# Final-stage residual held in one resident SBUF buffer, and expert-tile destination computation split in two

A Trainium2 kernel in raw Bass, reviewed for correctness before it was run.

## The reference

~~~python
import numpy as np
import jax
import jax.numpy as jnp
def _softmax(x, axis=-1):
    return jax.nn.softmax(x, axis=axis)
def _gelu(x):
    return jax.nn.gelu(x, approximate=True)
def _silu(x):
    return jax.nn.silu(x)
def _sigmoid(x):
    return jax.nn.sigmoid(x)
def _layernorm(x, axis=-1, eps=1e-05):
    m = jnp.mean(x, axis=axis, keepdims=True)
    v = jnp.var(x, axis=axis, keepdims=True)
    return (x - m) / jnp.sqrt(v + eps)
def _scatter_add(tgt, idx, src, axis=0):
    return tgt.at[idx].add(src)
def _segment_sum(src, seg, n):
    return jax.ops.segment_sum(src, seg, n)
kernel_name = 'mk_decoder_postln_d1_seqx_r4_56aba6'
def setup_inputs(seed: int=0):
    np.random.seed(seed)
    _w = jnp.asarray
    def _rec_inputs():
        import jax
        import jax.numpy as jnp
        _rk = jax.random.key(seed)
        x = 7.22e-05 + 1 * jax.random.normal(jax.random.fold_in(_rk, 1), (16, 256, 256), jnp.float32)
        _lenS = 256 - jax.random.randint(jax.random.fold_in(_rk, 7), (16,), 0, max(1, 256 // 4) + 1, jnp.int32)
        _lenS2 = 120 - jax.random.randint(jax.random.fold_in(_rk, 8), (16,), 0, max(1, 120 // 4) + 1, jnp.int32)
        _ctx_1024P = jax.random.normal(jax.random.fold_in(_rk, 11), (16, 16, 256), jnp.float32)
        _ctx_1024c = jax.random.dirichlet(jax.random.fold_in(_rk, 511), 0.3 * jnp.ones((16,), jnp.float32), (16, 120))
        _ctx_1024t = jnp.einsum('bsk,bkd->bsd', _ctx_1024c, _ctx_1024P)
        _ctx_1024t = _ctx_1024t * jax.lax.rsqrt(jnp.mean(jnp.square(_ctx_1024t)) + 1e-12) * 0.953939
        ctx_1024 = -4.77421e-07 + 0.031248 * (_ctx_1024t + 0.3 * jax.random.normal(jax.random.fold_in(_rk, 611), (16, 120, 256), jnp.float32))
        return (x, ctx_1024)
    x, ctx_1024 = _rec_inputs()
    def _L0_attn_setup():
        import jax, jax.numpy as jnp
        import numpy as np
        EMBED = 256
        HEADS = 16
        HEAD_DIM = EMBED // HEADS
        RANK = 8
        ALPHA = 16
        SCALE_LORA = ALPHA / RANK
        def _lora_linear(x, W, b, A, B):
            return x @ W.T + b + SCALE_LORA * (x @ A.T @ B.T)
        key = jax.random.key(seed)
        ks = jax.random.split(key, 17)
        d = {'x': jax.random.normal(ks[0], (2, 512, EMBED), dtype=jnp.float32)}
        names = ['q', 'k', 'v', 'o']
        i = 1
        for n in names:
            d[f'W{n}'] = jax.random.normal(ks[i], (EMBED, EMBED), dtype=jnp.float32) * 0.02
            i += 1
            d[f'b{n}'] = jnp.zeros((EMBED,), dtype=jnp.float32)
            d[f'A{n}'] = jax.random.normal(ks[i], (RANK, EMBED), dtype=jnp.float32) * 0.02
            i += 1
            d[f'B{n}'] = jax.random.normal(ks[i], (EMBED, RANK), dtype=jnp.float32) * 0.02
            i += 1
        return d
    _L0_attn_all = _L0_attn_setup()
    _L0_attn_in = {k: v for k, v in _L0_attn_all.items() if k in ('Wq', 'bq', 'Aq', 'Bq', 'Wk', 'bk', 'Ak', 'Bk', 'Wv', 'bv', 'Av', 'Bv', 'Wo', 'bo', 'Ao', 'Bo')}
    del _L0_attn_all
    def _L0_xattn_setup():
        import jax, jax.numpy as jnp
        import numpy as np
        E, T, H, F = (8, 256, 256, 1024)
        key = jax.random.key(seed)
        k1, k2, k3 = jax.random.split(key, 3)
        x = jax.random.normal(k1, (E, T, H), dtype=jnp.float32)
        w1 = jax.random.normal(k2, (E, F, H), dtype=jnp.float32) * (1.0 / np.sqrt(H))
        w2 = jax.random.normal(k3, (E, F, H), dtype=jnp.float32) * (1.0 / np.sqrt(F))
        return {'x': x, 'w1': w1, 'w2': w2}
    _L0_xattn_all = _L0_xattn_setup()
    _L0_xattn_in = {k: v for k, v in _L0_xattn_all.items() if k in ()}
    del _L0_xattn_all
    def _L0_ffn_setup():
        import jax, jax.numpy as jnp
        import numpy as np
        TOP_K = 2
        key = jax.random.key(seed)
        k1, k2, k3, k4 = jax.random.split(key, 4)
        B, T, C, E = (4, 512, 256, 8)
        x = jax.random.normal(k1, (B, T, C), dtype=jnp.float32)
        Wg = jax.random.normal(k2, (C, E), dtype=jnp.float32) * 0.02
        W1 = jax.random.normal(k3, (E, C, 4 * C), dtype=jnp.float32) * 0.02
        W2 = jax.random.normal(k4, (E, 4 * C, C), dtype=jnp.float32) * 0.02
        return {'x': x, 'Wg': Wg, 'W1': W1, 'W2': W2}
    _L0_ffn_all = _L0_ffn_setup()
    _L0_ffn_in = {k: v for k, v in _L0_ffn_all.items() if k in ('Wg', 'W1', 'W2')}
    del _L0_ffn_all
    return {'x': x, 'ctx_1024': ctx_1024, 'L0_attn_Wq': _L0_attn_in['Wq'], 'L0_attn_bq': _L0_attn_in['bq'], 'L0_attn_Aq': _L0_attn_in['Aq'], 'L0_attn_Bq': _L0_attn_in['Bq'], 'L0_attn_Wk': _L0_attn_in['Wk'], 'L0_attn_bk': _L0_attn_in['bk'], 'L0_attn_Ak': _L0_attn_in['Ak'], 'L0_attn_Bk': _L0_attn_in['Bk'], 'L0_attn_Wv': _L0_attn_in['Wv'], 'L0_attn_bv': _L0_attn_in['bv'], 'L0_attn_Av': _L0_attn_in['Av'], 'L0_attn_Bv': _L0_attn_in['Bv'], 'L0_attn_Wo': _L0_attn_in['Wo'], 'L0_attn_bo': _L0_attn_in['bo'], 'L0_attn_Ao': _L0_attn_in['Ao'], 'L0_attn_Bo': _L0_attn_in['Bo'], 'L0_ffn_Wg': _L0_ffn_in['Wg'], 'L0_ffn_W1': _L0_ffn_in['W1'], 'L0_ffn_W2': _L0_ffn_in['W2']}
def reference(x, ctx_1024, L0_attn_Wq, L0_attn_bq, L0_attn_Aq, L0_attn_Bq, L0_attn_Wk, L0_attn_bk, L0_attn_Ak, L0_attn_Bk, L0_attn_Wv, L0_attn_bv, L0_attn_Av, L0_attn_Bv, L0_attn_Wo, L0_attn_bo, L0_attn_Ao, L0_attn_Bo, L0_ffn_Wg, L0_ffn_W1, L0_ffn_W2):
    import jax
    import jax.numpy as jnp
    def _L0_attn_ref(x, Wq, bq, Aq, Bq, Wk, bk, Ak, Bk, Wv, bv, Av, Bv, Wo, bo, Ao, Bo):
        import jax, jax.numpy as jnp
        import numpy as np
        EMBED = 256
        HEADS = 16
        HEAD_DIM = EMBED // HEADS
        RANK = 8
        ALPHA = 16
        SCALE_LORA = ALPHA / RANK
        def _lora_linear(x, W, b, A, B):
            return x @ W.T + b + SCALE_LORA * (x @ A.T @ B.T)
        N, S, _ = x.shape
        Q = _lora_linear(x, Wq, bq, Aq, Bq).reshape(N, S, HEADS, HEAD_DIM)
        K = _lora_linear(x, Wk, bk, Ak, Bk).reshape(N, S, HEADS, HEAD_DIM)
        V = _lora_linear(x, Wv, bv, Av, Bv).reshape(N, S, HEADS, HEAD_DIM)
        energy = jnp.einsum('nqhd,nkhd->nhqk', Q, K) / jnp.sqrt(jnp.float32(HEAD_DIM))
        attn = jax.nn.softmax(energy, axis=-1)
        out = jnp.einsum('nhqk,nkhd->nqhd', attn, V).reshape(N, S, EMBED)
        return _lora_linear(out, Wo, bo, Ao, Bo)
    def _L0_xattn_ref(x, w1, w2):
        import jax, jax.numpy as jnp
        import numpy as np
        E, T, H, F = (8, 256, 256, 1024)
        h = jnp.einsum('eth,efh->etf', x, w1)
        g = jax.nn.gelu(h, approximate=True)
        out = jnp.einsum('etf,efh->eth', g, w2)
        return out
    def _L0_ffn_ref(x, Wg, W1, W2):
        import jax, jax.numpy as jnp
        import numpy as np
        TOP_K = 2
        B, T, C = x.shape
        E = W1.shape[0]
        xf = x.reshape(-1, C)
        N = xf.shape[0]
        gate = jax.nn.softmax(xf @ Wg, axis=-1)
        top_w, top_i = jax.lax.top_k(gate, TOP_K)
        top_w = top_w / (top_w.sum(axis=-1, keepdims=True) + 1e-09)
        h = jnp.maximum(jnp.einsum('nc,ecf->nef', xf, W1), 0.0)
        y = jnp.einsum('nef,efc->nec', h, W2)
        comb = jnp.zeros((N, E), dtype=xf.dtype).at[jnp.arange(N)[:, None], top_i].add(top_w)
        out = jnp.einsum('nec,ne->nc', y, comb)
        return out.reshape(B, T, C)
    x = _layernorm(x + _L0_attn_ref(x, L0_attn_Wq, L0_attn_bq, L0_attn_Aq, L0_attn_Bq, L0_attn_Wk, L0_attn_bk, L0_attn_Ak, L0_attn_Bk, L0_attn_Wv, L0_attn_bv, L0_attn_Av, L0_attn_Bv, L0_attn_Wo, L0_attn_bo, L0_attn_Ao, L0_attn_Bo), axis=-1)
    x = _layernorm(x + _L0_xattn_ref(x, ctx_1024, ctx_1024), axis=-1)
    x = _layernorm(x + _L0_ffn_ref(x, L0_ffn_Wg, L0_ffn_W1, L0_ffn_W2), axis=-1)
    return x
_drawn_inputs = setup_inputs
def setup_inputs(seed=0):
    import zlib
    import numpy as np
    out = dict(_drawn_inputs(seed))
    spreads = {'L0_attn_bq': (0.0, 0.8),
     'L0_attn_bk': (0.0, 2.0),
     'L0_attn_bv': (0.0, 0.1),
     'L0_attn_bo': (0.0, 0.365)}
    factors = {'L0_attn_Wq': 8.0,
     'L0_attn_Aq': 8.0,
     'L0_attn_Bq': 8.0,
     'L0_attn_Wk': 8.0,
     'L0_attn_Ak': 8.0,
     'L0_attn_Bk': 8.0,
     'L0_attn_Wv': 6.314,
     'L0_attn_Av': 8.0,
     'L0_attn_Bv': 8.0,
     'L0_attn_Ao': 8.0,
     'L0_attn_Bo': 8.0}
    for name, (base, spread) in spreads.items():
        noise = np.random.default_rng([zlib.crc32(name.encode()), seed]).standard_normal(out[name].shape)
        drawn = base * np.exp(spread * noise) if base else spread * noise
        out[name] = jnp.asarray(drawn.astype(out[name].dtype))
    for name, factor in factors.items():
        out[name] = (out[name] * factor).astype(out[name].dtype)
    return out
~~~

## The kernel before

This version passed the check below.

Parts that the change does not touch are left out, as marked.

~~~python
import concourse.bass as bass
from concourse import mybir
from contextlib import ExitStack
class Chain:
    def __init__(self, eng, sem, piece, steps):
        self.eng, self.sem, self.base, self.steps, self.n = eng, sem, piece * steps, steps, 0
    def __call__(self, ins, wait=None):
        self.n += 1
        assert self.n <= self.steps
        ins.then_inc(self.sem, 1)
        if wait:
            wait(self.eng, (self.sem, self.base + self.n))
        else:
            self.eng.wait_ge(self.sem, self.base + self.n)
    def end(self):
        assert self.n == self.steps, (self.n, self.steps)
class Stages:
    def __init__(self, i, batches):
        self.next = 0 <= i + 1 < batches
        self.cur = 0 <= i < batches
        self.post = 0 <= i - 1 < batches
        self.gate = 0 <= i - 2 < batches
def decoder_layer(nc, x, xT, ctx, ctxT, WqT, WkT, WvT, WoT, Aq, Ak, Av, Ao, BqT, BkT, BvT, BoT,
# ... lines 24 to 26 left out
    ALU, ACT, AX = mybir.AluOpType, mybir.ActivationFunctionType, mybir.AxisListType
    ds = bass.ds
    P = 128
    NB, T, C = x.shape
    S2 = ctx.shape[1]
    R = Aq.shape[0]
    LORA = 2.0
    D = 16
    H = C // D
    KC, TC = C // P, T // P
    HG = 4
    G = H // HG
    HR = P // HG
    MROW = 4 * D
    KROWS = MROW + 2
    E, F = W1.shape[0], W1.shape[2]
    FC = F // P
    N = NB * T
    NT = N // P
    ET = 256
    ETC = ET // P
    CAP = N + ET
    TILES = (2 * N + E * (ET - 1)) // ET
    ROW = C + 2
    DROP = 2 * N
    EPS = 1e-5
    XS, WS = 4.0, 16.0
    EXP_MASK, EXP_ONE = 0x7F800000, 1 << 23
    CUM = 288
    ROOT_BITS = 0x5F3759DF
    GELU_A, GELU_C = 0.044715, 0.7978845608028654
# ... lines 58 to 62 left out
    q_parts = nc.dram_tensor("q_parts", [H, 3, D, T], F32, kind="Internal").ap()
    k_parts = nc.dram_tensor("k_parts", [H, 2, D, T], F32, kind="Internal").ap()
    x2_rows = nc.dram_tensor("x2_rows", [N, C], F32, kind="Internal").ap()
    sent = nc.dram_tensor("sent", [E * CAP, ROW], F32, kind="Internal").ap()
    mixed = nc.dram_tensor("mixed", [2 * N, C], F32, kind="Internal").ap()
# ... lines 68 to 70 left out
    with es:
        def sem(name):
            return es.enter_context(nc.semaphore(name))
        def pb(name):
            return es.enter_context(nc.psum_tensor(name, [P, 512], F32))
        top = [(nc.sbuf_base + 63) // 64 * 64]
        def sb(name, shape, dt):
            width = 2 if dt == F16 else 4
            for s in shape[1:]:
                width *= s
            t = nc.alloc_sbuf_tensor_at(name, shape, dt, offset=top[0])
            top[0] += (width + 31) // 32 * 32
            assert top[0] <= nc.sbuf_usable_end, (name, top[0])
            return t
        w_high = [sb("w1_high", [P, E, KC * F], F16), sb("w2_high", [P, E, FC * C], F16)]
        w_low = [sb("w1_low", [P, E, KC * F], F16), sb("w2_low", [P, E, FC * C], F16)]
# ... lines 87 to 91 left out
        count = sb("count", [P, E], F32)
        logits = sb("logits", [P, NT, E], F32)
        picked = sb("picked", [P, 2, NT], F32)
        weight = sb("weight", [P, 2, NT], F32)
        token = sb("token", [P, TC], F32)
        phase = top[0]
# ... lines 98 to 138 left out
        lora_b = sb("lora_b", [R, 4, C], F32)
        absmax = sb("absmax", [P, 2], F32)
        peak = sb("peak", [2, 1], F32)
        diag = sb("diag", [2, 2], F32)
        ones_2 = sb("ones_2", [2, P], F32)
        wpow = sb("wpow", [P, 2 * E], F32)
        winv = sb("winv", [P, 2 * E], F32)
        top[0] = phase
        xt = sb("xt", [P, ETC, ROW], F32)
        xs = [sb(n, [P, KC, ET], F16) for n in ("xs_high", "xs_low")]
        hs = [sb(n, [P, FC, ET], F16) for n in ("hs_high", "hs_low")]
        ys = sb("ys", [P, ETC, C], F32)
        meta_next = sb("meta_next", [P, ETC, 2], F32)
        other = sb("other", [P, ETC], F32)
        dest = sb("dest", [P, ETC], I32)
        fx = [sb(f"fx{i}", [P, TC, C], F32) for i in range(2)]
        fy = [sb(f"fy{i}", [P, 2, TC, C], F32) for i in range(2)]
        fo = [sb(f"fo{i}", [P, TC, C], F32) for i in range(2)]
        fbn = sb("fbn", [P, 2, TC, 6], F32)
        fmv = sb("fmv", [P, 2, TC, 2], F32)
        frs = sb("frs", [P, 2, TC, 2], F32)
        froot = sb("froot", [P, 2, TC, 1], F32)
        pad = sb("pad", [P, ETC, ROW], F32)
        fulls = sb("fulls", [P, FC * 2], F32)
        over = sb("over", [P, E, FC * 2], F32)
        num = sb("num", [P, E], F32)
        tiles_of = sb("tiles_of", [P, E], F32)
        last_of = sb("last_of", [P, E], F32)
        base_of = sb("base_of", [P, E], F32)
        ones_e = sb("ones_e", [P, E], F32)
        tau = sb("tau", [P, TILES], F32)
# ... lines 170 to 173 left out
        cnt_i = sb("cnt_i", [P, E], I32)
        chosen = sb("chosen", [P, 2, NT, E], F32)
        gmax = sb("gmax", [P, NT], F32)
        gate = sb("gate", [P, NT, E], F32)
        gprod = sb("gprod", [P, 2, NT, E], F32)
        gscale = sb("gscale", [P, 2, NT], F32)
        gsum = sb("gsum", [P, NT], F32)
        assert N // ET == FC * 2
        S = [pb(f"S{i}") for i in range(2)]
        ST = [pb(f"ST{i}") for i in range(2)]
        PV = [pb(f"PV{i}") for i in range(2)]
        M = [pb(f"M{i}") for i in range(2)]
        HB = [S[0], S[1], ST[0], ST[1]]
        YB, XB = PV, M[0]
# ... lines 188 to 243 left out
        x2T_copied = sem("x2T_copied")
        x2_stored = sem("x2_stored")
        lg_done = sem("lg_done")
        lg_copied = sem("lg_copied")
        choice = sem("choice")
        cum_copied = sem("cum_copied")
        seat_chain = sem("seat_chain")
        rows_sent = sem("rows_sent")
        post_const = sem("post_const")
        table = sem("table")
        pad_sent = sem("pad_sent")
        gating = sem("gating")
        gate_exp = sem("gate_exp")
        tile_loaded = sem("tile_loaded")
        turned = sem("turned")
        xs_high_done = sem("xs_high_done")
        xs_low_done = sem("xs_low_done")
        up_done = sem("up_done")
        hid_high = sem("hid_high")
        hid_low = sem("hid_low")
        down_done = sem("down_done")
        dest_chain = sem("dest_chain")
        y_copied = sem("y_copied")
        y_sent = sem("y_sent")
        fin_loaded = [sem(f"fin_loaded{i}") for i in range(2)]
        fin_chain = sem("fin_chain")
        fin_ready = sem("fin_ready")
        fin_stored = [sem(f"fin_stored{i}") for i in range(2)]
        FOLDS = 4
        CHOICE_STEPS, SEAT_STEPS, TABLE_STEPS = 6, 5, 14
        NEWTON = 3
        NORM_STEPS = 2 + 2 + 3 * NEWTON + 1
        FIN_STEPS = 2 + NORM_STEPS
        block = es.enter_context(nc.Block())
        def wait(eng, s, value):
            if not isinstance(value, int) or value > 0:
                eng.wait_ge(s, value)
        def pipeline(eng, body):
            for i in range(-1, 3):
                body(i, Stages(i, NB))
            with eng.Fori(0, NB - 4, 1) as n:
                body(n + 3, Stages(3, NB))
            for i in range(NB - 1, NB + 2):
                body(i, Stages(i, NB))
        def wait_apart(eng, *waits):
            values = [(s, v if isinstance(v, int) else eng.to_reg(v)) for s, v in waits]
            eng.wait_ge(const_ready, 1)
            for s, value in values:
                wait(eng, s, value)
        def at(v, n):
            return v[n] if isinstance(n, int) else v[ds(n, 1)][0]
        def min_of(n):
            return min(n, NB) if isinstance(n, int) else n
        def scored(i, g, st):
            return (i, g + 1, st.cur) if g < G - 1 else (i + 1, 0, st.next)
        @block.sync
        def _(sp):
            for w_sb, w in ((wq, WqT), (wk, WkT), (wv, WvT)):
                sp.dma_start(w_sb[:, :, :], w.rearrange("(k p) n -> p k n", p=P)).then_inc(lora_loaded, 16)
            sp.dma_start(bqk[:, 0, :], bq).then_inc(lora_loaded, 16)
            sp.dma_start(bqk[:, 1, :], bk).then_inc(lora_loaded, 16)
            sp.dma_start(bv_all[:, :], bv.rearrange("(a n) -> a n", a=1).to_broadcast([P, C])).then_inc(lora_loaded, 16)
            sp.dma_start(wg[:, :, :], Wg.rearrange("(k p) e -> p k e", p=P)).then_inc(lora_loaded, 16)
            for n, a in enumerate((Aq, Ak, Av)):
                sp.dma_start(lora_a[:, n, :], a).then_inc(lora_loaded, 16)
            for n, b in enumerate((BqT, BkT, BvT, BoT)):
                sp.dma_start(lora_b[:, n, :], b).then_inc(lora_loaded, 16)
# ... lines 311 to 325 left out
            def body(i, st):
                b = i + 1
                if st.next:
                    wait(sp, v_proj, b)
                    sp.dma_start(xT_sb[:, :, :], at(x_ch, b)).then_inc(xT_loaded, 16)
                if st.post:
                    wait(sp, xo_done, i - 1)
                    sp.dma_start(cT[:, :, :], at(ctx_ch, i - 1)).then_inc(cT_loaded, 16)
                    sp.dma_start(cr[:, :], at(ctx, i - 1)).then_inc(cr_loaded, 16)
                for g in range(G):
                    if st.next and g < KC:
# ... lines 337 to 343 left out
                    if g == 0 and st.post:
                        sp.dma_start(x1[:, :, :], at(x_tok, i - 1)).then_inc(x_loaded, 16)
                    if g == 0 and st.gate:
                        x2_v = x2_rows.rearrange("(b c p) n -> b p c n", p=P, c=TC)
                        sp.dma_start(at(x2_v, i - 2), x2[:, :, 0:C]).then_inc(x2_stored, 16)
                    if st.next:
                        wait_apart(sp, (part_sent[g // 2], 80 * (b + 1)), (st_done, H * i + HG * (g + 1)))
                        hd = slice(g * HG, (g + 1) * HG)
                        for dst, row, src in ((qs, 0, q_rows[0:2 * D, hd]), (qs, 2 * D, q_rows[D:3 * D, hd]),
                                              (ks, 0, k_rows[:, hd]), (ks, 2 * D, k_rows[:, hd])):
                            sp.dma_start(dst[row:row + 2 * D, g, :, :].bitcast(F32), src).then_inc(slot_loaded[g], 16)
            pipeline(sp, body)
            def load_tile(t):
                row = sp.value_load(tab[0:1, 1, t:t + 1] if isinstance(t, int) else tab[0:1, 1, ds(t, 1)],
                                    min_val=0, max_val=E * CAP - ET)
                sp.dma_start(xt[:, :, :], sent[ds(row, ET), :].rearrange("(c p) n -> p c n", p=P)).then_inc(tile_loaded, 16)
            sp.wait_ge(table, TABLE_STEPS)
            sp.wait_ge(pad_sent, 16 * E)
            sp.wait_ge(rows_sent, 64 * NB)
            load_tile(0)
            with sp.Fori(0, TILES - 1, 1) as t:
                sp.wait_ge(turned, t + 1)
                sp.wait_ge(dest_chain, 3 * t + 1)
                load_tile(t + 1)
            sp.wait_ge(y_sent, 16 * ETC * TILES)
            sp.wait_ge(x2_stored, 16 * NB)
            fin_x = x2_rows.rearrange("(b c p) n -> b p c n", p=P, c=TC)
            fin_y = [mixed[k * N:(k + 1) * N, :].rearrange("(b c p) n -> b p c n", p=P, c=TC) for k in range(2)]
            out_v = out.rearrange("b (c p) n -> b p c n", p=P)
            def load_fin(n, q):
                b = n * 2 + q
                sp.dma_start(fx[q][:, :, :], at(fin_x, b)).then_inc(fin_loaded[q], 16)
                for k in range(2):
                    sp.dma_start(fy[q][:, k, :, :], at(fin_y[k], b)).then_inc(fin_loaded[q], 16)
            def store_fin(n, q):
                b = n * 2 + q
                sp.wait_ge(fin_ready, TC * (b + 1))
                sp.dma_start(at(out_v, b), fo[q][:, :, :]).then_inc(fin_stored[q], 16)
            load_fin(0, 0)
            load_fin(0, 1)
            with sp.Fori(0, NB // 2 - 1, 1) as n:
                for q in range(2):
                    store_fin(n, q)
                    load_fin(n + 1, q)
            for q in range(2):
                store_fin(NB // 2 - 1, q)
            for q in range(2):
                sp.wait_ge(fin_stored[q], 16 * NB // 2)
        @block.gpsimd
        def _(pool):
# ... lines 394 to 402 left out
            g.memset(lora_ao[:, :, :], 0.0).then_inc(const_ready, 1)
            pool.wait_ge(const_ready, 1)
            g.affine_select(out=ident[:, :], in_=ident[:, :], compare_op=ALU.not_equal, fill=1.0,
                            base=0, pattern=[[-1, P]], channel_multiplier=1)
            g.affine_select(out=before[:, :], in_=before[:, :], compare_op=ALU.is_gt, fill=0.0,
                            base=0, pattern=[[1, P]], channel_multiplier=-1).then_inc(const_ready, 1)
            pool.wait_ge(low_done, 2 * E)
            pool.wait_ge(scale_done, E + 1)
            pool.wait_ge(fold_done, FOLDS)
            g.memset(ks[MROW:KROWS, :, :, :].bitcast(F32), 1.0).then_inc(rows_const, 1)
            pool.wait_ge(rows_const, 1)
            g.memset(va[:, :, :, D:HR], 1.0).then_inc(rows_const, 1)
            pool.wait_ge(rows_const, 2)
            def body(i, st):
                for gr in range(G):
                    if st.next:
                        wait_apart(pool, (st_done, H * i + HG * (gr + 1)))
                        g.memset(qs[MROW:KROWS, gr, :, :].bitcast(F32), 0.0).then_inc(mrow_zero, 1)
                        zeroed = [(mrow_zero, G * (i + 1) + gr + 1)]
                    else:
                        zeroed = []
                    if gr == 2 and st.post:
                        wait_apart(pool, (h_copied, i), *zeroed)
                        link = Chain(pool, gelu_in, i - 1, 3)
                        link(g.tensor_tensor(hu, hv, hv, ALU.mult), wait_apart)
                        link(g.tensor_scalar(hu, hu, GELU_A, 1.0, ALU.mult, ALU.add), wait_apart)
                        link(g.tensor_tensor(hu, hu, hv, ALU.mult), wait_apart)
                    if gr == 3 and st.post:
                        wait_apart(pool, (tanh_done, i), *zeroed)
                        link = Chain(pool, gelu_out, i - 1, 2)
                        link(g.tensor_scalar(hu, hu, 1.0, None, ALU.add), wait_apart)
                        link(g.tensor_tensor(hv, hu, hv, ALU.mult), wait_apart)
                    if gr == 3 and st.gate:
                        wait_apart(pool, (x2_ready, i - 1), (choice, CHOICE_STEPS * (i - 1)), (seat_chain, SEAT_STEPS * (i - 1)))
                        for k in range(2):
                            for c in range(TC):
                                g.indirect_dma_start(
                                    out=sent, out_offset=bass.IndirectOffsetOnAxis(seat_i[:, k, c:c + 1], 0),
                                    in_=x2[:, c, :], in_offset=None).then_inc(rows_sent, 16)
            pipeline(pool, body)
            pool.wait_ge(rows_sent, 64 * NB)
            g.memset(pad[:, :, :], 0.0).then_inc(post_const, 1)
            pool.wait_ge(post_const, 1)
            g.memset(pad[:, :, C:C + 1], float(DROP))
            g.memset(ones_e[:, :], 1.0)
            g.iota(fulls[:, :], pattern=[[ET, N // ET]], base=0, channel_multiplier=0, allow_small_or_imprecise_dtypes=True)
            g.iota(tau[:, :], pattern=[[1, TILES]], base=0, channel_multiplier=0,
                   allow_small_or_imprecise_dtypes=True).then_inc(post_const, 1)
            pool.wait_ge(table, TABLE_STEPS)
            pool.wait_ge(post_const, 2)
            for e in range(E):
                row = pool.value_load(cnt_i[0:1, e:e + 1], min_val=0, max_val=E * CAP - ET)
                pool.dma_start(sent[ds(row, ET), :].rearrange("(c p) n -> p c n", p=P), pad[:, :, :]).then_inc(pad_sent, 16)
            with pool.Fori(0, TILES, 1) as t:
                wait_apart(pool, (y_copied, t + 1), (dest_chain, 3 * t + 3))
                for c in range(ETC):
                    g.indirect_dma_start(
                        out=mixed, out_offset=bass.IndirectOffsetOnAxis(dest[:, c:c + 1], 0),
                        in_=ys[:, c, :], in_offset=None, bounds_check=2 * N - 1, oob_is_err=False).then_inc(y_sent, 16)
        @block.scalar
        def _(act):
            a = nc.scalar
            for e in range(E):
                act.wait_ge(scale_done, e + 1)
                for w in range(2):
                    a.activation(w_high[w][:, e, :], stage[e % 2][:, w, :], ACT.Identity,
                                 scale=winv[:, 2 * e + w:2 * e + w + 1]).then_inc(high_done, 1)
            def body(i, st):
                b = i + 1
                for g in range(G):
                    sb_, sg, s_on = scored(i, g, st)
                    for j in range(HG):
# ... lines 475 to 478 left out
                        if j == 1 and g == 0 and st.gate:
                            act.wait_ge(ln2_stats, NORM_STEPS * (i - 1))
                            wait(act, x2_stored, 16 * (i - 2))
                            wait(act, rows_sent, 64 * (i - 2))
                            for c in range(TC):
                                last = a.activation(x2[:, c, 0:C], x1[:, c, :], ACT.Identity, bias=rstd[:, 1, c, 1:2],
                                                    scale=rstd[:, 1, c, 0:1])
                            last.then_inc(x2_ready, 1)
# ... lines 487 to 489 left out
                    if g < KC and st.next:
                        act.wait_ge(qk_proj, KC * b + g + 1)
                        wait(act, part_sent[1 - g], 80 * (b + g))
                        for n in range(2):
                            last = a.activation(part[:, 2 * n, :], M[0][:, n * T:(n + 1) * T], ACT.Identity,
                                                bias=bqk[:, n, g:g + 1])
                        last.then_inc(qk_high, 1)
                    if g == 2 and st.post:
                        act.wait_ge(ln1_stats, NORM_STEPS * i)
                        for c in range(TC):
                            last = a.activation(x1[:, c, :], x1[:, c, :], ACT.Identity, bias=rstd[:, 0, c, 1:2],
                                                scale=rstd[:, 0, c, 0:1])
                        last.then_inc(x1_ready, 1)
                        act.wait_ge(x1T_done, i)
                        a.activation(x1T[:, :, :].rearrange("p k t -> p (k t)"), M[0][:, :], ACT.Copy).then_inc(x1T_copied, 1)
                    if s_on:
                        act.wait_ge(mT_done, G * sb_ + sg + 1)
                        wait(act, mrow_set[sg - 1], 16 * (sb_ + 1) if sg else 16 * sb_)
                        a.activation(mT[:, :], M[1][0:2 * HG, 0:T], ACT.Copy).then_inc(mT_copied, 1)
                        act.wait_ge(mT_copied, G * sb_ + sg + 1)
# ... lines 510 to 530 left out
            def tile(t, more):
# ... lines 532 to 535 left out
                    turn(t + 1)
                act.wait_ge(down_done, t + 1)
                wait(act, y_sent, 16 * ETC * t)
                for c in range(ETC):
                    last = a.activation(ys[:, c, :], YB[c][:, 0:C], ACT.Copy)
                last.then_inc(y_copied, 1)
            turn(0)
            tile(0, True)
            with act.Fori(0, TILES - 2, 1) as t:
                tile(t + 1, True)
            tile(TILES - 1, False)
            def fin(n, q):
                act.wait_ge(fin_chain, FIN_STEPS * (2 * n + q + 1))
                wait(act, fin_stored[q], 16 * n)
                for c in range(TC):
                    a.activation(fo[q][:, c, :], fx[q][:, c, :], ACT.Identity, bias=frs[:, q, c, 1:2],
                                 scale=frs[:, q, c, 0:1]).then_inc(fin_ready, 1)
            for q in range(2):
                fin(0, q)
            with act.Fori(0, NB // 2 - 1, 1) as n:
                for q in range(2):
                    fin(n + 1, q)
        @block.vector
        def _(dve):
            v = nc.vector
            dve.wait_ge(lora_loaded, 16 * 14)
            dve.wait_ge(wo_loaded, 16 * 6)
            for n, w_sb in enumerate((wq, wk, wv)):
                dve.wait_ge(lora_done, n + 1)
                flat = w_sb[:, :, :].rearrange("p k n -> p (k n)")
                last = v.scalar_tensor_tensor(flat, (S[0], S[1], ST[0])[n][:, :], LORA, flat, ALU.mult, ALU.add)
                if n:
                    last.then_inc(fold_done, 1)
                else:
                    link = Chain(dve, fold_chain, 0, 1)
                    link(last)
                    v.tensor_scalar(flat, flat, float(D) ** -0.5, None, ALU.mult)
# ... lines 573 to 578 left out
            for e in range(E):
                dve.wait_ge(stage_loaded[e % 2], 32 * (e // 2 + 1))
                v.tensor_reduce(absmax[:, :], stage[e % 2][:, :, :], AX.X, ALU.max, apply_absolute_value=True).then_inc(absmax_done, 1)
                link = Chain(dve, diag_chain, e, 1)
                dve.wait_ge(absmax_turned, e + 1)
                link(v.tensor_reduce(peak[:, :], M[0][0:2, 0:P], AX.X, ALU.max))
                v.tensor_scalar(diag[:, :], ident[0:2, 0:2], peak[:, 0:1], None, ALU.mult).then_inc(diag_done, 1)
                dve.wait_ge(peak_spread, e + 1)
                link = Chain(dve, scale_chain, e, 2)
                pw = wpow[:, 2 * e:2 * e + 2]
                link(v.tensor_scalar(pw, M[1][:, 0:2], 2.0 ** -60, None, ALU.max))
# ... lines 590 to 608 left out
            def norm_stats(eng_sem, piece, z, which):
                link = Chain(dve, eng_sem, piece, NORM_STEPS)
                for c in range(TC):
                    last = v.bn_stats(bn[:, which, c, :], z[:, c, :])
                link(last, wait_apart)
                for c in range(TC):
# ... lines 615 to 618 left out
            def body(i, st):
                b = i + 1
                for g in range(G):
                    sb_, sg, s_on = scored(i, g, st)
                    if s_on:
# ... lines 624 to 628 left out
                        wait(dve, mT_done, G * sb_ + sg)
                        link = Chain(dve, msplit, G * sb_ + sg, 2)
                        link(v.tensor_copy(mm[:, :, 0:HG], mx[:, :, :]))
                        v.tensor_tensor(mm[:, :, HG:2 * HG], mx[:, :, :], mm[:, :, 0:HG].bitcast(F32), ALU.subtract).then_inc(msplit, 1)
# ... lines 633 to 645 left out
                    if g % 2 and st.cur:
                        wait_apart(dve, (pv_done, G * i + g + 1), (o_done, i))
                        pair = on[:, g - 1:g + 1, :].rearrange("p g t -> p (g t)")
                        v.stream_shuffle(pair, PV[g // 2][:, :], [r + D if r < D else r for r in range(HR)]).then_inc(den_ready, 1)
                        dve.wait_ge(den_ready, 4 * i + g)
                        v.reciprocal(pair, pair).then_inc(den_ready, 1)
                        dve.wait_ge(den_ready, 4 * i + g + 1)
                        v.tensor_tensor(pair, PV[g // 2][:, :], pair, ALU.mult).then_inc(norm_done, 1)
                    if g == 1 and st.gate:
                        dve.wait_ge(lg_copied, i - 1)
                        c0 = ds((i - 2) * TC, TC) if not isinstance(i, int) else slice((i - 2) * TC, (i - 1) * TC)
                        wait(dve, rows_sent, 64 * (i - 2))
                        link = Chain(dve, choice, i - 2, CHOICE_STEPS)
                        v.tensor_copy(logits[:, c0, :], lg[:, :, :])
                        for c in range(TC):
# ... lines 661 to 681 left out
                    if g == 2 and st.gate:
                        dve.wait_ge(cum_copied, i - 1)
                        link = Chain(dve, seat_chain, i - 2, SEAT_STEPS)
                        link(v.tensor_tensor(seat[:, :, :], cum[:, 0:TC, :], count[:, :].unsqueeze(1).to_broadcast([P, TC, E]), ALU.add))
                        link(v.tensor_tensor(count[:, :], cum[:, TC, :], count[:, :], ALU.add))
# ... lines 687 to 689 left out
                        link(v.tensor_reduce(seat_k[:, :, :], pick[:, :, :, :], AX.X, ALU.add))
                        wait(dve, rows_sent, 64 * (i - 2))
                        link(v.tensor_copy(seat_i[:, :, :], seat_k[:, :, :]))
                    if g == 3 and st.post:
# ... lines 694 to 699 left out
            dve.wait_ge(post_const, 2)
            link = Chain(dve, table, 0, TABLE_STEPS)
            link(v.scalar_tensor_tensor(num[:, :], iota_e[:, :], -float(CAP), count[:, :], ALU.mult, ALU.add))
            link(v.tensor_tensor(over[:, :, :], num[:, :].unsqueeze(2).to_broadcast([P, E, N // ET]),
# ... lines 704 to 724 left out
            def spread(t):
                return t.unsqueeze(2).to_broadcast([P, NT, E])
            def gating_weights():
                n = [1]
# ... lines 729 to 732 left out
                for k in range(2):
                    v.tensor_tensor(chosen[:, k], iota_e[:, :].unsqueeze(1).to_broadcast([P, NT, E]), spread(picked[:, k, :]), ALU.is_equal)
                link(v.tensor_reduce(gmax[:, :], logits[:, :, :], AX.X, ALU.max))
                link(v.tensor_tensor(gate[:, :, :], logits[:, :, :], spread(gmax[:, :]), ALU.subtract))
# ... lines 737 to 742 left out
                link(last)
                link(v.tensor_reduce(weight[:, :, :], gprod[:, :, :, :], AX.X, ALU.add))
                link(v.scalar_tensor_tensor(gsum[:, :], weight[:, 0, :], 1e-9, weight[:, 1, :], ALU.add, ALU.add))
                link(v.reciprocal(gsum[:, :], gsum[:, :]))
                for k in range(2):
                    last = v.tensor_tensor(gprod[:, k, :, :], chosen[:, k, :, :], yscale[:, :].unsqueeze(1).to_broadcast([P, NT, E]), ALU.mult)
                link(last)
                link(v.tensor_reduce(gscale[:, :, :], gprod[:, :, :, :], AX.X, ALU.add))
                link(v.tensor_tensor(weight[:, :, :], weight[:, :, :], gsum[:, :].unsqueeze(1).to_broadcast([P, 2, NT]), ALU.mult))
                link(v.tensor_tensor(weight[:, :, :], weight[:, :, :], gscale[:, :, :], ALU.mult))
            gating_weights()
            def turn(t):
                dve.wait_ge(xs_high_done, t + 1)
                v.scalar_tensor_tensor(xs[1][:, :, :].rearrange("p k t -> p (k t)"), XB[:, :], XS,
                                       xs[0][:, :, :].rearrange("p k t -> p (k t)"), ALU.mult, ALU.subtract).then_inc(xs_low_done, 1)
            def dests(t):
                dve.wait_ge(tile_loaded, 16 * (t + 1))
                link = Chain(dve, dest_chain, t, 3)
                link(v.tensor_copy(meta_next[:, :, :], xt[:, :, C:ROW]))
                e_col = tile_e[:, t:t + 1] if isinstance(t, int) else tile_e[:, ds(t, 1)]
                link(v.tensor_scalar(other[:, :], meta_next[:, :, 1], e_col, float(N), ALU.not_equal, ALU.mult))
                wait(dve, y_sent, 16 * ETC * t)
                link(v.tensor_tensor(dest[:, :], other[:, :], meta_next[:, :, 0], ALU.add))
            def tile(t, more):
                for q in range(FC // 2):
                    dve.wait_ge(hid_high, FC // 2 * t + q + 1)
                    v.scalar_tensor_tensor(hs[1][:, 2 * q:2 * q + 2, :].rearrange("p f t -> p (f t)"), HB[q][:, :], 0.0,
                                           hs[0][:, 2 * q:2 * q + 2, :].rearrange("p f t -> p (f t)"),
                                           ALU.max, ALU.subtract).then_inc(hid_low, 1)
                dests(t)
                if more:
                    turn(t + 1)
            turn(0)
            tile(0, True)
            with dve.Fori(0, TILES - 2, 1) as t:
                tile(t + 1, True)
            tile(TILES - 1, False)
            def fin(n, q):
                dve.wait_ge(fin_loaded[q], 48 * (n + 1))
                link = Chain(dve, fin_chain, 2 * n + q, FIN_STEPS)
                for k in range(2):
                    for c in range(TC):
                        t = 2 * (2 * n + q) + c
                        w_col = weight[:, k, ds(t, 1)]
                        last = v.scalar_tensor_tensor(fx[q][:, c, :], fy[q][:, k, c, :], w_col, fx[q][:, c, :], ALU.mult, ALU.add)
                    link(last)
                for c in range(TC):
                    last = v.bn_stats(fbn[:, q, c, :], fx[q][:, c, :])
                link(last, wait_apart)
                for c in range(TC):
                    last = v.bn_aggr(fmv[:, q, c, :], fbn[:, q, c, :])
                link(last)
                scale_and_shift(link, fmv[:, q], frs[:, q], froot[:, q])
                link.end()
            with dve.Fori(0, NB // 2, 1) as n:
                for q in range(2):
                    fin(n, q)
        @block.tensor
        def _(pe):
            mmul = nc.tensor.matmul
            pe.wait_ge(lora_loaded, 16 * 14)
            pe.wait_ge(wo_loaded, 16 * 6)
            for n in range(3):
                for k in range(KC):
                    last = mmul((S[0], S[1], ST[0])[n][:, k * C:(k + 1) * C], lora_a[:, n, k * P:(k + 1) * P], lora_b[:, n, :],
                                start=True, stop=True)
                last.then_inc(lora_done, 1)
            for g in range(G):
                last = mmul((ST[1], PV[0])[g // 2][:, g % 2 * C:(g % 2 + 1) * C], lora_ao[:, g, :], lora_b[:, 3, :],
                            start=True, stop=True)
# ... lines 813 to 819 left out
            def mixing_bank_free(i, g):
# ... lines 821 to 824 left out
                elif g == 2:
                    wait(pe, z1_done, min_of(i))
                else:
                    wait(pe, h_copied, min_of(i))
                    wait(pe, cum_copied, min_of(i - 1))
            def body(i, st):
                b = i + 1
                for g in range(G):
# ... lines 833 to 847 left out
                    if g < KC and st.next:
                        pe.wait_ge(xT_loaded, 16 * (b + 1))
                        wait(pe, v_ready if g == 0 else qk_low, b if g == 0 else 2 * b + 1)
                        for n, w in enumerate((wq, wk)):
                            for k in range(KC):
# ... lines 853 to 855 left out
                    if g == 2 and st.post:
                        pe.wait_ge(x1_ready, i)
                        if st.next:
                            pe.wait_ge(qk_low, KC * (b + 1))
                        else:
                            pe.wait_ge(x1T_copied, i - 1)
                        for k in range(KC):
# ... lines 863 to 865 left out
                    if g == 3 and st.next:
                        if st.post:
                            pe.wait_ge(x1T_copied, i)
                        else:
                            pe.wait_ge(qk_low, KC * (b + 1))
                        for c in range(TC):
# ... lines 872 to 954 left out
            def turn(t):
                pe.wait_ge(tile_loaded, 16 * (t + 1))
                wait(pe, xs_low_done, t)
                for k in range(KC):
                    for c in range(ETC):
                        last = nc.tensor.transpose(XB[:, k * ET + c * P:k * ET + (c + 1) * P], xt[:, c, k * P:(k + 1) * P], ident[:, :])
                last.then_inc(turned, 1)
            def tile(t, more):
                e = pe.value_load(tab[0:1, 0, t:t + 1] if isinstance(t, int) else tab[0:1, 0, ds(t, 1)], min_val=0, max_val=E - 1)
                pe.wait_ge(xs_low_done, t + 1)
                for q in range(FC // 2):
                    for f in (2 * q, 2 * q + 1):
                        n = 0
                        for k in range(KC):
                            for w, xp in ((w_high[0], xs[0]), (w_high[0], xs[1]), (w_low[0], xs[0])):
                                last = mmul(HB[q][:, f % 2 * ET:(f % 2 + 1) * ET],
                                            w[:, ds(e, 1), k * F + f * P:k * F + (f + 1) * P].rearrange("p a f -> p (a f)"),
                                            xp[:, k, :], start=n == 0, stop=n == 3 * KC - 1)
                                n += 1
                    last.then_inc(up_done, 1)
                if more:
                    turn(t + 1)
                wait(pe, y_copied, t)
                for f in range(FC):
                    if f % 2 == 0:
# ... lines 980 to 991 left out
def kernel(x, ctx_1024, L0_attn_Wq, L0_attn_bq, L0_attn_Aq, L0_attn_Bq, L0_attn_Wk, L0_attn_bk, L0_attn_Ak,
# ... lines 993 to 1011 left out
    args = [nc.dram_tensor(k, a.shape, mybir.dt.from_np(a.dtype), kind="ExternalInput").ap() for k, a in arrays.items()]
    out = nc.dram_tensor("out", x.shape, mybir.dt.float32, kind="ExternalOutput").ap()
# ... lines 1014 to 1017 left out
~~~

## The change

The change takes work off the tail of the mixture-of-experts phase. All rows of `x2_rows` are loaded once into a resident `fx` of [P, NT, C], overlapping the expert tiles, so the final combine loads only the two expert outputs per batch. The per-tile scatter indices are split: `halves(t)` copies the row metadata and computes the slot offset early, so that `xt` is freed sooner. Only the last add into `dest` waits for the previous scatter, and it signals the Pool engine through `dest_ready` without stalling VectorE.

~~~diff
--- before.py
+++ after.py
@@ -150,9 +150,9 @@
         ys = sb("ys", [P, ETC, C], F32)
         meta_next = sb("meta_next", [P, ETC, 2], F32)
         other = sb("other", [P, ETC], F32)
         dest = sb("dest", [P, ETC], I32)
-        fx = [sb(f"fx{i}", [P, TC, C], F32) for i in range(2)]
+        fx = sb("fx", [P, NT, C], F32)
         fy = [sb(f"fy{i}", [P, 2, TC, C], F32) for i in range(2)]
         fo = [sb(f"fo{i}", [P, TC, C], F32) for i in range(2)]
         fbn = sb("fbn", [P, 2, TC, 6], F32)
         fmv = sb("fmv", [P, 2, TC, 2], F32)
@@ -261,12 +261,14 @@
         up_done = sem("up_done")
         hid_high = sem("hid_high")
         hid_low = sem("hid_low")
         down_done = sem("down_done")
-        dest_chain = sem("dest_chain")
+        meta_chain = sem("meta_chain")
+        dest_ready = sem("dest_ready")
         y_copied = sem("y_copied")
         y_sent = sem("y_sent")
         fin_loaded = [sem(f"fin_loaded{i}") for i in range(2)]
+        fx_loaded = sem("fx_loaded")
         fin_chain = sem("fin_chain")
         fin_ready = sem("fin_ready")
         fin_stored = [sem(f"fin_stored{i}") for i in range(2)]
         FOLDS = 4
@@ -291,8 +293,10 @@
             for s, value in values:
                 wait(eng, s, value)
         def at(v, n):
             return v[n] if isinstance(n, int) else v[ds(n, 1)][0]
+        def row_of(t, n):
+            return t[:, n, :] if isinstance(n, int) else t[:, ds(n, 1), :].rearrange("p a n -> p (a n)")
         def min_of(n):
             return min(n, NB) if isinstance(n, int) else n
         def scored(i, g, st):
             return (i, g + 1, st.cur) if g < G - 1 else (i + 1, 0, st.next)
@@ -356,24 +360,23 @@
             def load_tile(t):
                 row = sp.value_load(tab[0:1, 1, t:t + 1] if isinstance(t, int) else tab[0:1, 1, ds(t, 1)],
                                     min_val=0, max_val=E * CAP - ET)
                 sp.dma_start(xt[:, :, :], sent[ds(row, ET), :].rearrange("(c p) n -> p c n", p=P)).then_inc(tile_loaded, 16)
+            sp.wait_ge(x2_stored, 16 * NB)
+            sp.wait_ge(rows_sent, 64 * NB)
+            sp.dma_start(fx[:, :, :], x2_rows.rearrange("(c p) n -> p c n", p=P)).then_inc(fx_loaded, 16)
             sp.wait_ge(table, TABLE_STEPS)
             sp.wait_ge(pad_sent, 16 * E)
-            sp.wait_ge(rows_sent, 64 * NB)
             load_tile(0)
             with sp.Fori(0, TILES - 1, 1) as t:
                 sp.wait_ge(turned, t + 1)
-                sp.wait_ge(dest_chain, 3 * t + 1)
+                sp.wait_ge(meta_chain, 2 * t + 1)
                 load_tile(t + 1)
             sp.wait_ge(y_sent, 16 * ETC * TILES)
-            sp.wait_ge(x2_stored, 16 * NB)
-            fin_x = x2_rows.rearrange("(b c p) n -> b p c n", p=P, c=TC)
             fin_y = [mixed[k * N:(k + 1) * N, :].rearrange("(b c p) n -> b p c n", p=P, c=TC) for k in range(2)]
             out_v = out.rearrange("b (c p) n -> b p c n", p=P)
             def load_fin(n, q):
                 b = n * 2 + q
-                sp.dma_start(fx[q][:, :, :], at(fin_x, b)).then_inc(fin_loaded[q], 16)
                 for k in range(2):
                     sp.dma_start(fy[q][:, k, :, :], at(fin_y[k], b)).then_inc(fin_loaded[q], 16)
             def store_fin(n, q):
                 b = n * 2 + q
@@ -453,9 +456,9 @@
             for e in range(E):
                 row = pool.value_load(cnt_i[0:1, e:e + 1], min_val=0, max_val=E * CAP - ET)
                 pool.dma_start(sent[ds(row, ET), :].rearrange("(c p) n -> p c n", p=P), pad[:, :, :]).then_inc(pad_sent, 16)
             with pool.Fori(0, TILES, 1) as t:
-                wait_apart(pool, (y_copied, t + 1), (dest_chain, 3 * t + 3))
+                wait_apart(pool, (y_copied, t + 1), (dest_ready, t + 1))
                 for c in range(ETC):
                     g.indirect_dma_start(
                         out=mixed, out_offset=bass.IndirectOffsetOnAxis(dest[:, c:c + 1], 0),
                         in_=ys[:, c, :], in_offset=None, bounds_check=2 * N - 1, oob_is_err=False).then_inc(y_sent, 16)
@@ -547,9 +550,9 @@
             def fin(n, q):
                 act.wait_ge(fin_chain, FIN_STEPS * (2 * n + q + 1))
                 wait(act, fin_stored[q], 16 * n)
                 for c in range(TC):
-                    a.activation(fo[q][:, c, :], fx[q][:, c, :], ACT.Identity, bias=frs[:, q, c, 1:2],
+                    a.activation(fo[q][:, c, :], row_of(fx, 2 * (2 * n + q) + c), ACT.Identity, bias=frs[:, q, c, 1:2],
                                  scale=frs[:, q, c, 0:1]).then_inc(fin_ready, 1)
             for q in range(2):
                 fin(0, q)
             with act.Fori(0, NB // 2 - 1, 1) as n:
@@ -754,47 +757,48 @@
             def turn(t):
                 dve.wait_ge(xs_high_done, t + 1)
                 v.scalar_tensor_tensor(xs[1][:, :, :].rearrange("p k t -> p (k t)"), XB[:, :], XS,
                                        xs[0][:, :, :].rearrange("p k t -> p (k t)"), ALU.mult, ALU.subtract).then_inc(xs_low_done, 1)
-            def dests(t):
+            def halves(t):
                 dve.wait_ge(tile_loaded, 16 * (t + 1))
-                link = Chain(dve, dest_chain, t, 3)
+                link = Chain(dve, meta_chain, t, 2)
                 link(v.tensor_copy(meta_next[:, :, :], xt[:, :, C:ROW]))
                 e_col = tile_e[:, t:t + 1] if isinstance(t, int) else tile_e[:, ds(t, 1)]
                 link(v.tensor_scalar(other[:, :], meta_next[:, :, 1], e_col, float(N), ALU.not_equal, ALU.mult))
-                wait(dve, y_sent, 16 * ETC * t)
-                link(v.tensor_tensor(dest[:, :], other[:, :], meta_next[:, :, 0], ALU.add))
             def tile(t, more):
+                halves(t)
                 for q in range(FC // 2):
                     dve.wait_ge(hid_high, FC // 2 * t + q + 1)
                     v.scalar_tensor_tensor(hs[1][:, 2 * q:2 * q + 2, :].rearrange("p f t -> p (f t)"), HB[q][:, :], 0.0,
                                            hs[0][:, 2 * q:2 * q + 2, :].rearrange("p f t -> p (f t)"),
                                            ALU.max, ALU.subtract).then_inc(hid_low, 1)
-                dests(t)
+                wait(dve, y_sent, 16 * ETC * t)
+                v.tensor_tensor(dest[:, :], other[:, :], meta_next[:, :, 0], ALU.add).then_inc(dest_ready, 1)
                 if more:
                     turn(t + 1)
             turn(0)
             tile(0, True)
             with dve.Fori(0, TILES - 2, 1) as t:
                 tile(t + 1, True)
             tile(TILES - 1, False)
             def fin(n, q):
-                dve.wait_ge(fin_loaded[q], 48 * (n + 1))
+                dve.wait_ge(fin_loaded[q], 32 * (n + 1))
                 link = Chain(dve, fin_chain, 2 * n + q, FIN_STEPS)
                 for k in range(2):
                     for c in range(TC):
-                        t = 2 * (2 * n + q) + c
-                        w_col = weight[:, k, ds(t, 1)]
-                        last = v.scalar_tensor_tensor(fx[q][:, c, :], fy[q][:, k, c, :], w_col, fx[q][:, c, :], ALU.mult, ALU.add)
+                        z = row_of(fx, 2 * (2 * n + q) + c)
+                        w_col = weight[:, k, ds(2 * (2 * n + q) + c, 1)]
+                        last = v.scalar_tensor_tensor(z, fy[q][:, k, c, :], w_col, z, ALU.mult, ALU.add)
                     link(last)
                 for c in range(TC):
-                    last = v.bn_stats(fbn[:, q, c, :], fx[q][:, c, :])
+                    last = v.bn_stats(fbn[:, q, c, :], row_of(fx, 2 * (2 * n + q) + c))
                 link(last, wait_apart)
                 for c in range(TC):
                     last = v.bn_aggr(fmv[:, q, c, :], fbn[:, q, c, :])
                 link(last)
                 scale_and_shift(link, fmv[:, q], frs[:, q], froot[:, q])
                 link.end()
+            dve.wait_ge(fx_loaded, 16)
             with dve.Fori(0, NB // 2, 1) as n:
                 for q in range(2):
                     fin(n, q)
         @block.tensor
~~~

## The check

The check is the build for the chip, then a run in the instruction-level simulator with its race detector on. The run must end, and the outputs must be finite and agree with the reference within bounds. The ways it can end:

A. it passes
B. a data race: two accesses to the same memory (SBUF, PSUM or DRAM) that nothing orders, a PSUM bank conflict among them
C. a semaphore race: a wait that different increments can meet, or an increment or clear that is not ordered with a wait and can change what the wait sees
D. deadlock or hang: instructions wait on each other for ever, whether the build finds the cycle, the simulator stops, or the run times out
E. NaN or inf turns up in an output or on the way
F. wrong values: finite, but they differ from the reference by more than the check allows
G. a read of memory that was never written or still holds another tile's data, or an access out of bounds
H. the build refuses the kernel: no space, an operand or instruction that the hardware rules do not allow, or a check of the builder such as low-precision accumulation
I. the chip stops the program with an error

## The review, before the run

**meta_next and other across tiles (least trusted).**
- In the old `dests`, all three operations went through `link`. VectorE therefore waited for the `dest` add before going on.
- Now the add is `v.tensor_tensor(dest[:, :], other[:, :], meta_next[:, :, 0], ALU.add).then_inc(dest_ready, 1)`, and VectorE never waits on `dest_ready`.
- After the add of tile t, VectorE runs `turn(t + 1)`, which waits `xs_high_done` t+2. It then runs `halves(t + 1)`, which waits `tile_loaded` 16*(t+2) and overwrites `meta_next`.
- Neither wait implies that the add has finished:
  - The load of tile t+1 needs only `turned` t+1 and `meta_chain` 2t+1, and both come before the add.
  - `xs_high_done` t+2 follows from PE's transposes and ACT, which do not depend on `dest`.
  - `y_sent` 32*(t+1) would cover the add, but VectorE waits for it only after `halves(t + 1)`.
- The add's read of `meta_next` and the next copy's write are thus ordered only by VectorE's program order. The later overwrite of `other` follows the copy's `link`, whose in-order completion covers the add.
- In-order streaming probably keeps the values right. A detector that wants completion proved by a semaphore on the same engine would report a write after an unfinished read.
- The rest of the visible VectorE code waits after nearly every dependent step, so nothing visible shows this pattern being accepted.

**Phase aliasing.**
- `fx` grows from 2 × 2 KiB to 32×256×4 = 32 KiB. `fy`, `fo`, `pad`, the table and the gating buffers therefore move up 28 KiB over other first-phase buffers.
- The `fx` load waits for `x2_stored` 16*NB and `rows_sent` 64*NB. The last row scatter follows the choice and seat chains, so first-phase compute is finished.
- The Pool memset of `pad` waits only for `rows_sent`, not for the last `x2_stored` DMA, which reads `x2`. If `pad` or the buffers after it now overlap `x2`, that is a race. The layout of `x2` is not shown.

**Space.**
- The four weight buffers take 128 KiB. The last phase now comes to about 69 KiB, and the long-lived small buffers to about 3 KiB. That is roughly 200 KiB against about 208 KiB usable on the Trainium skill's SBUF page, so it should fit, but not by much.

**xt.** `sp.wait_ge(turned, t + 1)` and `sp.wait_ge(meta_chain, 2 * t + 1)` cover both readers. `meta_chain` rises by 2 per tile and its first step is the copy. Safe.

**dest.** The overwrite waits `y_sent` 16*ETC*t, so the earlier scatters have read it. `dest_ready` rises once per tile and Pool waits t+1. VectorE cannot run ahead of Pool. Safe.

**tile_loaded.** Only one load is in flight, and each load follows both consumers of the previous one. Safe.

**Final loads.** `fin_loaded[q]` now gets two DMAs, 32 per trip, and the wait is 32*(n+1). A reload of `fy[q]` follows `fin_ready`, hence the VectorE reads and the ACT reads of `frs`. Safe.

**fx order.** VectorE waits `fx_loaded` 16 once. ACT reads after `fin_chain`. No slot is reused. Safe.

**Indices.** x2 rows are stored as (b c p), so column 2b+c of the `(c p)` view matches `2 * (2 * n + q) + c`. The maximum is 2*(14+1)+1 = 31 < 32. `row_of` yields [P, 256] in both forms, and the PE weight operand already uses the same `ds` with `rearrange`.

**Deadlock.** `halves(t)` needs a tile that `turn(t)` already required. The `y_sent` wait stays where it was, after the hidden-layer loop. The new early waits in sync depend only on phase-one work. No cycle.

**Numerics and initialisation.** The arithmetic and the operation order of the combine are unchanged. Every `fx` element is loaded before use.

Chances: A 0.40, B 0.47, C 0.02, D 0.02, E 0.01, F 0.02, G 0.01, H 0.05, I 0.00.

Forecast: B.

## The result

The version failed with a data race.

~~~text
RaceCondition: Single-core race (core 0)
WRITE(meta_next_115) without proper synchronization with prior op READ(meta_next_115) which is DVE instruction #1522, but this WRITE is only synchronized with DVE instructions through #1517.
Prior Instruction I-3083 : DVE TensorTensor out=[dt.int32@dest_117_set:[[2, 128], [1, 2]]] in=[dt.float32@other_116_set:[[2, 128], [1, 2]], dt.float32@meta_next_115_set:[[4, 128], [2, 2]]] op=AluOpType.add  update:S[dest_ready]++1
Current Instruction I-3096 : DVE TensorCopy wait:S[tile_loaded]>=R[DVE_tmp_3093] out=[dt.float32@meta_next_115_set:[[4, 128], [1, 4]]] in=[dt.float32@xt_109_set+256:[[516, 128], [258, 2], [1, 2]]]  update:S[meta_chain]++1
~~~

## The repair

A later version passed the same check. Against the failing version:

~~~diff
--- before.py
+++ after.py
@@ -754,18 +754,19 @@
                 link(v.tensor_tensor(weight[:, :, :], weight[:, :, :], gsum[:, :].unsqueeze(1).to_broadcast([P, 2, NT]), ALU.mult))
                 link(v.tensor_tensor(weight[:, :, :], weight[:, :, :], gscale[:, :, :], ALU.mult))
             gating_weights()
             def turn(t):
                 dve.wait_ge(xs_high_done, t + 1)
                 v.scalar_tensor_tensor(xs[1][:, :, :].rearrange("p k t -> p (k t)"), XB[:, :], XS,
                                        xs[0][:, :, :].rearrange("p k t -> p (k t)"), ALU.mult, ALU.subtract).then_inc(xs_low_done, 1)
             def halves(t):
                 dve.wait_ge(tile_loaded, 16 * (t + 1))
+                wait(dve, dest_ready, t)
                 link = Chain(dve, meta_chain, t, 2)
                 link(v.tensor_copy(meta_next[:, :, :], xt[:, :, C:ROW]))
                 e_col = tile_e[:, t:t + 1] if isinstance(t, int) else tile_e[:, ds(t, 1)]
                 link(v.tensor_scalar(other[:, :], meta_next[:, :, 1], e_col, float(N), ALU.not_equal, ALU.mult))
             def tile(t, more):
                 halves(t)
                 for q in range(FC // 2):
                     dve.wait_ge(hid_high, FC // 2 * t + q + 1)
                     v.scalar_tensor_tensor(hs[1][:, 2 * q:2 * q + 2, :].rearrange("p f t -> p (f t)"), HB[q][:, :], 0.0,
@@ -782,19 +783,19 @@
             tile(TILES - 1, False)
             def fin(n, q):
                 dve.wait_ge(fin_loaded[q], 32 * (n + 1))
                 link = Chain(dve, fin_chain, 2 * n + q, FIN_STEPS)
                 for k in range(2):
                     for c in range(TC):
                         z = row_of(fx, 2 * (2 * n + q) + c)
                         w_col = weight[:, k, ds(2 * (2 * n + q) + c, 1)]
                         last = v.scalar_tensor_tensor(z, fy[q][:, k, c, :], w_col, z, ALU.mult, ALU.add)
-                    link(last)
+                    link(last, wait_apart)
                 for c in range(TC):
                     last = v.bn_stats(fbn[:, q, c, :], row_of(fx, 2 * (2 * n + q) + c))
                 link(last, wait_apart)
                 for c in range(TC):
                     last = v.bn_aggr(fmv[:, q, c, :], fbn[:, q, c, :])
                 link(last)
                 scale_and_shift(link, fmv[:, q], frs[:, q], froot[:, q])
                 link.end()
             dve.wait_ge(fx_loaded, 16)
~~~

## Which parts matter

Each of these was run through the same check:

- only the part of the repair at lines 763 to 763 (from `link = Chain(dve, meta_chain, t, 2)`) of the failing version: passed the check
- only the part of the repair at lines 791 to 791 (from `link(last)`) of the failing version: failed with a data race, as before

## Why

**The fault.** In the failing version the last step of the destination arithmetic reads `meta_next` and only signals:

`v.tensor_tensor(dest[:, :], other[:, :], meta_next[:, :, 0], ALU.add).then_inc(dest_ready, 1)`

VectorE never waits on `dest_ready`; only Pool does. The next write of `meta_next` is the first step of the following tile's `halves`:

`link(v.tensor_copy(meta_next[:, :, :], xt[:, :, C:ROW]))`

Before the change the add was the third step of `dest_chain`. `link` made VectorE wait for its completion, so the next copy was ordered after it.

**Which trip.** The prior instruction prints no wait. Inside the loop the add follows `wait(dve, y_sent, 16 * ETC * t)` with a register value. For tile 0 the value is the integer 0, and the helper `wait` emits nothing. The prior instruction is therefore the add of `tile(0, True)`.

The current instruction waits on `tile_loaded` with a register, so it is the copy inside the `Fori`. On the first trip this is `halves(1)`.

**The numbers.** F is 1024, so `FC` is 8 and a tile has four hidden-layer steps. If the detector counts VectorE's compute instructions, tile 0 counts back from the add as follows:
- #1522 is the add.
- #1518 to #1521 are the four `scalar_tensor_tensor` steps.
- #1517 is the `tensor_scalar` into `other`.
- #1516 is the copy.

The `tensor_scalar` is the last instruction that VectorE waited for, through `meta_chain`. This matches "only synchronized with DVE instructions through #1517".

**Why no other wait closes it.** Between the two accesses VectorE waits for `xs_high_done` 2 and `tile_loaded` 32. The load of tile 1 needed `turned` 1 and `meta_chain` 1, both available before the add. The `y_sent` wait of tile 1 would imply the add through Pool's `dest_ready` wait. It comes after `halves(1)`, too late for this copy.

In later tiles the `y_sent` wait before the add of tile t covers the adds of earlier tiles, but not tile t's own add. By the code, every following copy has the same gap.

**The repair.** `wait(dve, dest_ready, t)` in `halves` makes VectorE wait until t adds have completed before it overwrites `meta_next` for tile t. The same wait orders the later overwrite of `other`.

It is real ordering on the completion of the reading instruction itself. It cannot deadlock, because the awaited add lies earlier in VectorE's own code and depends on nothing after it. The add stays asynchronous until the next tile needs the buffer, so the purpose of the change survives.

**What the runs of parts decide.** The wait alone passed the check. The other edit alone, `link(last, wait_apart)` in `fin`, failed with a data race as before. The wait is the whole repair of this fault, and the edit in `fin` has nothing to do with it.

The pass with the wait alone also means that this check found no other failure in the larger `fx`, the moved buffers, the early `x2_rows` load or the new semaphore counts.

**Not settled.** No run shows whether any output value would have been wrong, or why the later version also changed `fin`.

## On a chip

Harm looks unlikely, but no run on a chip is shown. The Trainium skill's page "VectorE: DVE Perf Modes" says that the next op does not start until the pipe empties, but also that a next op that is not held starts earlier. The stale data it measured are read-after-write, whereas this is a write after a read. In the code the `turn` instruction and two semaphore waits also lie between the tiny add and the copy, so the objection is probably the checker's alone.

## The review in hindsight

The review named the buffer, both instructions and the right letter. The deciding step was to ask what each wait between the two accesses implies. It found that `turned` and `meta_chain` "both come before the add", and that `y_sent` would cover the add "but VectorE waits for it only after `halves(t + 1)`". It then reckoned that a detector might not take program order on one engine as proof, and the tool's message bears that out.

Its open doubt over `pad` and the moved buffers, and its doubt over space, are closed, as far as this check reaches, by the run with the wait alone, which passed. It gave B only 0.47 against 0.40 for a pass. The visible code already spoke for more: `Chain` waits for each linked step on VectorE's own semaphore, and the change had taken the add out of a chain.

## What to carry to other kernels

When an instruction is taken out of a chain of waits so that its engine need not stall, list every buffer it reads as well as the one it writes, and find the next writer of each, and the next reader of what it writes. Program order on one engine did not satisfy this race detector for a write after a read. A wait on the reader's own completion semaphore, placed just before the overwrite, was enough for this kernel to pass the check and kept the early start.
